# A change to a kernel

A Trainium2 kernel in raw Bass. Each change is traced through the code before it is run; then its result is given, and at the end why.

## The inputs

The reference program's inputs, by name, type and shape:

~~~text
x: float32 [8, 256, 512]
cond_2048: float32 [8, 512]
L0_cond_Wq: float32 [256, 256]
L0_cond_Wk: float32 [256, 256]
L0_cond_Wv: float32 [256, 256]
L0_cond_b: float32 [1]
L0_ffn_gate_W_packed: int32 [4096, 256]
L0_ffn_gate_scales: float32 [4096, 16]
L0_ffn_up_W_packed: int32 [4096, 256]
L0_ffn_up_scales: float32 [4096, 16]
L0_ffn_down_W_packed: int32 [512, 2048]
L0_ffn_down_scales: float32 [512, 128]
~~~

## The kernel

This version passes the check below. Parts that the changes do not touch are left out, as marked.

~~~python
from contextlib import ExitStack
import concourse.bass as bass
import numpy as np
from concourse import mybir
P = 128
B, C, T = 8, 256, 512
F = 4096
NHEAD, DH = 16, 16
CK = C // P
TT = T // P
BLOCK = 32
QUADS = NHEAD // 4
UNIT_HEADS = P // DH
HALF = 64
SLOTS = NHEAD // 2
SEED_ROW = 48
MAX_ROW = 51
STACK_ROWS = 53
SEED_Q = 1024.0
MASK_K = 32768.0
MAX_K = 16.0
SCORE_SCALE = DH ** -0.5
Y_SCALE = 64.0
W_SCALE = 64.0
I_SCALE = 64.0
CODE_SCALE = 2.0 ** 6
UNITS = F // P
GROUP = 4
CHUNKS = B * C // 512
STEPS = CHUNKS * UNITS
RING = 2 * GROUP
IN_RING = GROUP + 1
AHEAD_UNITS = 3
# ... lines 34 to 39 stand in the diff
STACK_DMAS = 10
MAX_DMAS = 2
def build(nc, x, mask, bias, wq, wk, wv, packed, scales, out):
    f32, f16, f8, u32 = mybir.dt.float32, mybir.dt.float16, mybir.dt.float8e4, mybir.dt.uint32
    ALU, ACT, AX = mybir.AluOpType, mybir.ActivationFunctionType, mybir.AxisListType
    ctx = ExitStack()
    with ctx:
        def sb(name, shape, dt):
            return ctx.enter_context(nc.sbuf_tensor(name, shape, dt))
        def ps(name, shape, dt):
            return ctx.enter_context(nc.psum_tensor(name, shape, dt))
        def sem(name):
            return ctx.enter_context(nc.semaphore(name))
# ... lines 53 to 73 stand in the diff
        v_half = wide[:, 2 * stack:2 * stack + 2 * v_words].rearrange(
            "p (u n c d) -> p u n c d", u=2, n=TT * UNIT_HEADS, c=2)
        parts = wide[:, 2 * stack + 2 * v_words:].rearrange("p (u n q) -> p u n q", u=2, q=T)
        qk = [[[parts[:, u, 2 * s + i, :] for i in range(2)] for u in range(2)] for s in range(2)]
        small = sb("small", [P, 2560], f32)
        x_in = small[:, 0:1024].rearrange("p (k t) -> p k t", k=CK)
        w_parts = [[small[:, 1024 + i * 512:1024 + (i + 1) * 512].bitcast(f16).rearrange(
            "p (e k o) -> p e k o", e=2, k=CK)[:, e] for e in range(2)] for i in range(3)]
        gelu = sb("gelu", [P, 2, T], f32)
        inter = sb("inter", [P, T], f32)
        av_sb = sb("av_sb", [P, T], f32)
        y_f = sb("y_f", [P, TT, 64], f32)
        y_rec = sb("y_rec", [P, TT, 4], f32)
        maxima = sb("maxima", [P, 2, 16], f32)
        max_rows = [sb("max_hi", [16, P], f16), sb("max_lo", [16, P], f16)]
        ident = sb("ident", [P, P], f32)
        any_key = sb("any_key", [P, B], f32)
        act_warm = sb("act_warm", [1, 1], f32)
# ... lines 92 to 98 stand in the diff
        mask_s = big[0:B, 4608:5120]
        any_b = big[0:B, 5120:5121]
        bias_b = big[0:B, 5121:5122]
        bias_s = big[0:B, 5122:5123]
        bias_hi = big[0:B, 5124:5125].bitcast(f16)[:, 0:1]
        bias_lo = big[0:B, 5125:5126]
        seed = big[0:B, 5632:5632 + 768].bitcast(f16).rearrange("b (r t) -> b r t", r=3)
        any_dram = nc.dram_tensor("any_keys", [B, 1], f32, kind="Internal").ap()
        seed_dram = nc.dram_tensor("seed_rows", [B, 3, T], f16, kind="Internal").ap()
# ... lines 108 to 117 stand in the diff
            return psum[:, 2 + r % 2 if j < LAST_SHARED else 4 + r, :]
        proj_in = [sem(f"proj_in{i}") for i in range(3)]
# ... lines 120 to 132 left out
        x_hi_s = sem("x_hi_s")
# ... lines 134 to 154 left out
        score_mm = sem("score_mm")
# ... lines 156 to 161 left out
        y_hi_s = sem("y_hi_s")
        y_lo_s = sem("y_lo_s")
        dq_in = [sem("dq_in0"), sem("dq_in1")]
        dq_step = sem("dq_step")
        w_f_s = sem("w_f_s")
        w_hi_s = sem("w_hi_s")
        w_lo_s = sem("w_lo_s")
# ... lines 169 to 174 stand in the diff
        inter_s = sem("inter_s")
        in_hi_s = sem("in_hi_s")
        in_lo_s = sem("in_lo_s")
        sum_mm = sem("sum_mm")
# ... lines 179 to 181 left out
        pool_spare = nc.gpsimd.alloc_register("pool_spare")
        block = ctx.enter_context(nc.Block())
# ... lines 184 to 205 left out
        def plan(g, first, last, shared):
            tile = AHEAD + sum(steps.split().count("m") for steps in PLAN[:g])
            for step in (SHARED_PLAN if shared else PLAN)[g].split():
# ... lines 209 to 218 left out
                if step == "m":
                    quad, at = 1 + tile // 16, tile % 16
# ... lines 221 to 242 left out
        def ffn(c):
            for u in range(UNITS * c, UNITS * (c + 1)):
                for step in ("G0", "G1", "G2", "G3", "U0", "U1", "U2", "U3"):
                    yield u, step, None
                if u >= GROUP and u % GROUP == 0:
# ... lines 248 to 259 stand in the diff
            for n, (b, g, step, _) in enumerate(steps):
                if step == "YN" and g == 0 and b >= SOLO and b % 2 == 0:
                    places = [m for m in range(n, len(steps)) if steps[m][2] == "|"]
                    ready.append(places[1] + 1)
# ... lines 264 to 269 stand in the diff
                for b, g, step, arg in span:
                    yield "attention", b, g, step, arg
# ... lines 272 to 279 left out
        def wait_from(eng, sem, value):
            if not isinstance(value, int) or value > 0:
                eng.wait_ge(sem, value)
        def wait_apart(eng, spare, sem, value):
            eng.wait_ge(sem, value)
            eng.reg_mov(spare, 0)
# ... lines 286 to 293 left out
        def load_x(sp, b):
            sp.dma_start(x_in, x[b].rearrange("(k p) t -> p k t", p=P)).then_inc(x_loaded, 16)
        def load_unit(sp, n):
            wait_from(sp, w_f_s, n - 1)
            sp.dma_start(dq_nibbles[:, n % 2, 1], packed[n]).then_inc(dq_in[n % 2], 16)
            sp.dma_start(dq_scales[:, n % 2],
                         scales[n].unsqueeze(1).broadcast_to([8, 16, WORDS])).then_inc(dq_in[n % 2], 16)
        def spill_unit(sp, n):
            sp.wait_ge(w_lo_s, n + 1)
            sp.dma_start(w_dram[n], w_ring[:, n % RING]).then_inc(w_out[n % RING], 16)
        def reload_unit(sp, n):
# ... lines 305 to 311 stand in the diff
                sp.dma_start(out[(4 * c + r) * P:(4 * c + r + 1) * P, :], acc[:, r, :]).then_inc(stored, 16)
        def load_rows(sp, c):
            wait_from(sp, stored, 64 * c)
            sp.dma_start(acc[:, :, :], x.rearrange("b (k p) t -> p (b k) t", p=P)[:, 4 * c:4 * c + 4, :]).then_inc(acc_in, 16)
# ... lines 316 to 319 left out
        def fill_half(eng, b, side, u, e):
# ... lines 321 to 328 left out
            eng.dma_start(k_stack[r + SEED_ROW:r + SEED_ROW + 3, side, slots, :],
                          seed_dram[b].unsqueeze(1).broadcast_to([3, 4, T])).then_inc(stack_in[u], 16)
        def fill_stack(sp, b, side, u, again):
            sp.wait_ge(qk_out[u], 64 * b + 64)
            if again:
                sp.wait_ge(score_mm, 32 * (b - 2) + 16 * u + 16)
# ... lines 335 to 340 left out
                    "e h (t q) -> e (h t) q", q=P), max_rows[i][:, :]).then_inc(max_in, 16)
# ... lines 342 to 348 stand in the diff
            if n >= RING:
# ... lines 350 to 360 stand in the diff
            done, nibbles = DQ_STEPS * n, dq_nibbles[:, n % 2]
            if k == 0:
                dve.wait_ge(dq_in[n % 2], 32 * (n // 2) + 32)
                nc.vector.tensor_scalar(nibbles[:, 0], nibbles[:, 1], 4, None,
# ... lines 365 to 376 stand in the diff
            load_x(sp, 0)
# ... lines 378 to 400 left out
            load_rows(sp, 0)
            for kind, b, g, step, arg in schedule():
                if kind == "ffn":
                    u, c = b, b // UNITS
# ... lines 405 to 411 stand in the diff
                            spill_unit(sp, n)
                    elif step == "U0" and c and u % UNITS == 1:
# ... lines 414 to 419 stand in the diff
                        load_x(sp, b + 2)
# ... lines 421 to 424 left out
                elif step == "G1":
# ... lines 426 to 431 stand in the diff
        def _(pool):
# ... lines 433 to 437 left out
            nc.gpsimd.memset(v_rows[:, :, :, DH:DH + 1], 1.0 / Y_SCALE).then_inc(fixed, 1)
            pool.wait_ge(fixed, 4)
            nc.gpsimd.memset(ident[:, :], 0.0).then_inc(ident_in, 1)
# ... lines 441 to 460 stand in the diff
                pool.wait_ge(av_done, kk - 2)
                wait_apart(pool, pool_spare, exp_done, 2 * kk + i + 1)
                nc.gpsimd.tensor_copy(p_half[:, half_slot(b, g, k), 0, :, i], p_new[:, i]).then_inc(p_hi_s, 1)
            def clear_v(u):
                wait_apart(pool, pool_spare, av_done, 16 * (HALVED - 1) + 8 * u + 8)
                nc.gpsimd.memset(v_slice(u)[:, :, 0, DH:32], 0.0).then_inc(v_cleared, 1)
                wait_apart(pool, pool_spare, v_cleared, u + 1)
                nc.gpsimd.memset(v_slice(u)[:, :, 0, DH:DH + 1], 1.0 / Y_SCALE).then_inc(v_summed, 1)
            x_low(0)
            def inter_low(u):
                wait_apart(pool, pool_spare, in_hi_s, u + 1)
                nc.gpsimd.tensor_tensor(in_lo[:, u % IN_RING, :], inter[:, :], in_hi[:, u % IN_RING, :],
                                        ALU.subtract).then_inc(in_lo_s, 1)
            for kind, b, g, step, arg in schedule():
                if kind == "ffn":
                    u = b
                    if step == "G1" and u:
# ... lines 478 to 483 stand in the diff
                    x_low(b + 1)
# ... lines 485 to 491 left out
        def _(act):
            def qk_part(b, side, u, first, bank):
# ... lines 494 to 499 left out
                scale = (1.0 if first else 1.0 / W_SCALE) if side else any_now[:, :]
                nc.scalar.activation(qk[side][u][0], bank, ACT.Copy, scale=scale).then_inc(qk_hi, 1)
            def v_part(b, u, first, scale):
# ... lines 503 to 505 left out
                if b >= HALVED:
                    nc.scalar.activation(v_slice(u)[:, :, 0, 0:DH],
                                         p_misc.rearrange("p (n d) -> p n d", d=DH),
                                         ACT.Copy, scale=scale).then_inc(v_hi_s, 1)
                    return
                nc.scalar.activation(v_rows[:, u, :, 0:DH], p_misc.rearrange("p (n d) -> p n d", d=DH),
                                     ACT.Copy, scale=scale).then_inc(v_ready, 1)
# ... lines 513 to 519 stand in the diff
                if not (first and g == 0):
                    act.wait_ge(max_in, 16 * MAX_DMAS * q)
                nc.scalar.activation(max_rows[0][:, :], p_misc[0:16, 0:P], ACT.Copy,
                                     scale=-1.0 / MAX_K).then_inc(max_hi_s, 1)
            act.dma_start(mask_all, mask[0].partition_broadcast(P)).then_inc(mask_in, 16)
            act.dma_start(mask_b, mask).then_inc(seed_in, 16)
            act.dma_start(bias_b, bias.partition_broadcast(B)).then_inc(seed_in, 16)
            act.wait_ge(warm_in, 1)
            nc.scalar.copy(act_warm[:, :], act_warm[:, :]).then_inc(act_own, 1)
# ... lines 529 to 544 left out
            def copy_av(q):
                act.wait_ge(av_done, 4 * q + 4)
                wait_from(act, y_t, q)
                nc.scalar.copy(av_sb[:, :], p_av).then_inc(av_out, 1)
# ... lines 549 to 555 stand in the diff
                if u >= IN_RING:
                    act.wait_ge(sum_mm, 4 * ((u - IN_RING) // GROUP + 1))
                nc.scalar.copy(in_hi[:, u % IN_RING, :], inter[:, :]).then_inc(in_hi_s, 1)
            for kind, b, g, step, arg in schedule():
                if kind == "ffn":
                    u = b
                    if step == "G0" and u:
                        inter_high(u - 1)
                    elif step == "G1" and AHEAD_UNITS <= u + AHEAD_UNITS - 1 < UNITS:
# ... lines 565 to 570 stand in the diff
                    k, i = int(step[1]), int(step[2])
                    act.wait_ge(score_mm, 8 * q + 2 * k + i + 1)
                    wait_from(act, av_done, 4 * q - 3 + k)
                    bank = score_bank(b, i)
                    if b >= HALVED:
                        n = 8 * (q - 4 * HALVED) + 2 * k + i
                        wait_from(act, p_lo_s, n - 1)
                        nc.scalar.activation(p_new[:, i], psum[:, bank:bank + 2, :], ACT.Exp,
                                             scale=SCORE_SCALE).then_inc(exp_done, 1)
                        continue
                    nc.scalar.activation(p_exp[:, k, :, i], psum[:, bank:bank + 2, :], ACT.Exp,
                                         scale=SCORE_SCALE).then_inc(exp_done, 1)
# ... lines 583 to 600 left out
        def _(dve):
# ... lines 602 to 658 left out
            for i in range(3):
                dve.wait_ge(wp_hi_s, i + 1)
                nc.vector.scalar_tensor_tensor(out=w_parts[i][1], in0=w_proj[i], scalar=W_SCALE, in1=w_parts[i][0],
                                               op0=ALU.mult, op1=ALU.subtract).then_inc(wp_lo_s, 1)
# ... lines 663 to 668 left out
            nc.vector.tensor_scalar(any_key[:, :], any_key[:, :], 1.0 / W_SCALE, None, ALU.mult).then_inc(dve_own, 1)
            dve.wait_ge(dve_own, 9)
            def inter_part(u):
# ... lines 672 to 678 stand in the diff
                dve.wait_ge(sum_mm, 4 * j + r + 1)
                if j % (UNITS // GROUP) == 0:
                    dve.wait_ge(acc_in, 16 * (j // (UNITS // GROUP)) + 16)
                else:
# ... lines 683 to 688 stand in the diff
                dve.wait_ge(av_done, kk - 2)
                slot = p_half[:, half_slot(b, g, k), :, :, i]
                nc.vector.tensor_tensor(slot[:, 1], p_new[:, i], slot[:, 0], ALU.subtract).then_inc(p_lo_s, 1)
            def v_low(b, u):
                dve.wait_ge(v_hi_s, 2 * (b - HALVED) + u + 1)
                nc.vector.scalar_tensor_tensor(out=v_slice(u)[:, :, 1, 0:DH],
                                               in0=p_misc.rearrange("p (n d) -> p n d", d=DH),
                                               scalar=1.0 / W_SCALE, in1=v_slice(u)[:, :, 0, 0:DH],
                                               op0=ALU.mult, op1=ALU.subtract).then_inc(v_ready, 1)
            late = None
            for kind, b, g, step, arg in schedule():
                if kind == "attention" and (step[0] == "S" and b >= HALVED or (b, step) == (B, "A2")):
                    if late:
                        p_low(*late)
                    late = (b, g, int(step[1]), int(step[2])) if step[0] == "S" else None
                if kind == "ffn":
                    u, n = b, b + AHEAD_UNITS
                    if step[0] == "G" and step[1] in "012" and n < UNITS:
                        decode(dve, n, int(step[1]))
                    elif step == "G3" and AHEAD_UNITS <= n - 1 < UNITS:
# ... lines 709 to 716 stand in the diff
                elif step == "m":
                    if b < SOLO:
                        reduce_maximum(*of_batch(b, arg[0]), arg[1])
                    elif arg[1] % 2:
                        reduce_pair(*of_batch(b, arg[0]), arg[1] - 1, 4)
# ... lines 722 to 734 left out
        def _(pe):
            def first_qk(side, u, bank):
                for k in range(CK):
                    last = nc.tensor.matmul(bank, w_proj[side][:, k, u * P:(u + 1) * P], x_in[:, k, :],
# ... lines 739 to 809 left out
            def product_v(b, g, k):
# ... lines 811 to 818 left out
                for e in range(2):
                    for i in range(2):
                        r = 64 * e + 32 * i
                        last = nc.tensor.matmul(p_av[r:r + 32, :], v_rows[:, *v_at(g, e, i, k), :],
                                                p_exp[:, k, e, i, :], start=(k == 0), stop=(k == TT - 1))
                last.then_inc(av_done, 1)
            def transpose_y(q):
                pe.wait_ge(av_out, q + 1)
                for t in range(TT):
                    last = nc.tensor.transpose(p_av[:, t * P:(t + 1) * P], av_sb[:, t * P:(t + 1) * P], ident[:, :])
# ... lines 829 to 838 left out
            pe.wait_ge(v_ready, 1)
            pe.wait_ge(ident_in, 2)
# ... lines 841 to 857 stand in the diff
            def gate(u, k):
                if k == 0:
                    if u % UNITS == 0:
                        pe.wait_ge(y_lo_s, 8 * (u // UNITS) + 8)
                    if u < UNITS:
                        pe.wait_ge(w_lo_s, u + 1)
# ... lines 864 to 882 stand in the diff
                    elif j < LAST_SHARED:
                        if r < 2:
                            pe.wait_ge((gelu_s, inter_s)[r], GROUP * j + GROUP + 1)
                        else:
# ... lines 887 to 905 stand in the diff
                    misc = (max_lo_s, q + 1)
                elif step[0] == "S":
                    scores(b, side, g, int(step[1]), int(step[2]))
                elif step == "m":
                    nb, ng = of_batch(b, arg[0])
# ... lines 911 to 924 left out
                elif step[0:2] in WORK and step[2] in "ab":
# ... lines 926 to 936 left out
                    else:
                        part = "QK".index(step[0])
                        project_qk(part, u, piece)
                        misc = (qk_lo, 4 * (b + 1) + 2 * u + part + 1)
def by_parity(a, axis):
    shape = a.shape
    a = a.reshape(*shape[:axis], shape[axis] // 256, 128, 2, *shape[axis + 1:])
    return a.swapaxes(axis + 1, axis + 2).reshape(shape)
def kernel(**inputs):
    import concourse.bacc as bacc
    import numpy as np
    from concourse.bass_utils import run_bass_kernel_spmd
# ... lines 949 to 957 stand in the diff
    arrays = {
        "x": by_parity(given["x"], 2),
# ... lines 960 to 976 left out
~~~

## The check

Each version is built for the chip and then run in the instruction-level simulator with its race detector on. The run must end, and the outputs must be finite and agree with the reference within bounds. A version can fail by a data race, a semaphore race, a deadlock, NaN or inf, wrong values, a read of memory that it has not written, or a refusal by the build. The simulator fills memory that was never written with NaN and refuses most reads of bytes that still belong to an earlier tile. The race detector takes semaphore waits and drains, with what follows from them, as order. Queue order serves between TensorE's matmuls and transposes, except in the row-tile case below; on another engine it does not order a compute instruction's write after an earlier compute instruction's read, whatever the distance. It also counts as data races, when nothing orders them, two engines on one PSUM bank and 32-partition quadrant, reads included; two matmuls from different row tiles of one tiling mode into one bank and quadrant; and two Pool instructions in which different Q7 cores both read or both write the same 16 partitions, the cores being counted from each operand's start partition. A wait on an engine's compute instruction covers its earlier compute instructions. Most reads of SBUF or PSUM bytes last written under another tensor's name are refused, padding included.

## Change 1, to the kernel above

~~~diff
--- before.py
+++ after.py
@@ -34,6 +34,13 @@
 LAST_CHUNK = (CHUNKS - 1) * UNITS
 LAST_SHARED = LAST_CHUNK // GROUP - 1
 SOLO = 2
+PAIRS = UNITS // 2
+PAIR_RING = 3
+BLOCKS = 7
+A11, A12, A22, S3, S4, S1, S2 = range(BLOCKS)
+B11, B21, B22, T1, T2, T3, T4 = range(BLOCKS)
+PRODUCTS = ((A11, B11), (S2, T2), (A12, B21), (S1, T1), (S3, T3), (S4, B22), (A22, T4))
+C11, C12, C21, C22 = range(4)
 HALVED = 4
 WORDS = 2 * P + 2 * P + 256
 DQ_STEPS = 3
@@ -53,21 +60,33 @@
         y_hi = sb("y_hi", [P, TT, 4 * C], f16)
         y_lo = sb("y_lo", [P, TT, 4 * C], f16)
         w_ring = sb("w_ring", [P, RING, 2, 2, WORDS], f16)
-        dq_nibbles = sb("dq_nibbles", [P, 2, 2, WORDS // 4], u32)
-        dq_scales = sb("dq_scales", [P, 2, WORDS], f32)
-        dq_size = sb("dq_size", [P, 2, WORDS // 4], u32)
-        dq_code = sb("dq_code", [P, 2, WORDS // 4], u32)
-        dq_w = sb("dq_w", [P, 2, WORDS], f32)
+        dq = sb("dq", [P, 4608], f32)
+        dq_scales = dq[:, 0:2 * WORDS].rearrange("p (n w) -> p n w", n=2)
+        dq_w = dq[:, 2 * WORDS:4 * WORDS].rearrange("p (e w) -> p e w", e=2)
+        dq_nibbles = dq[:, 4 * WORDS:5 * WORDS].bitcast(u32).rearrange("p (n e w) -> p n e w", n=2, e=2)
+        dq_size, dq_code = (dq[:, 5 * WORDS + i * WORDS // 2:5 * WORDS + (i + 1) * WORDS // 2].bitcast(u32).rearrange(
+            "p (e w) -> p e w", e=2) for i in range(2))
+        pair_w = dq[:, 0:2048].rearrange("p (u h w) -> p u h w", u=2, h=2)
+        s_sums = dq[:, 2048:3072].rearrange("p (n w) -> p n w", n=2)
+        s_half = dq[:, 3072:4096].bitcast(f16).rearrange("p (n a w) -> p n a w", n=2, a=2)
+        f_dram = nc.dram_tensor("w_whole", [UNITS, P, 2, 512], f32, kind="Internal").ap()
+        s_dram = nc.dram_tensor("w_sums", [PAIRS, P, 4, 2, 512], f16, kind="Internal").ap()
         w_dram = nc.dram_tensor("w_parts", [UNITS, P, 2, 2, WORDS], f16, kind="Internal").ap()
         big = sb("big", [P, 8192], f32)
         p_exp = big[:, :].rearrange("p (k e i q) -> p k e i q", k=TT, e=2, i=2)
         p_new = big[:, 0:2048].rearrange("p (n e q) -> p n e q", n=2, e=2)
         p_half = big[:, 2048:8192].bitcast(f16).rearrange("p (s c e i q) -> p s c e i q", s=3, c=2, e=2, i=2)
+        pair_c = big[:, 0:4096].rearrange("p (r m n t) -> p r m n t", r=2, m=2, n=4)
+        u2 = big[:, 4096:4608].rearrange("p (m t) -> p m t", m=2)
+        pair_in = [big[:, 4608 + i * 1536:6144 + i * 1536].bitcast(f16).rearrange("p (r w) -> p r w", r=PAIR_RING)
+                   for i in range(2)]
         acc = sb("acc", [P, 4, T], f32)
         stack = NHEAD * T
         wide = sb("wide", [P, 3 * stack], f16)
         q_stack = wide[:, 0:stack].rearrange("p (b s q) -> p b s q", b=2, q=T)
         k_stack = wide[:, stack:2 * stack].rearrange("p (b s q) -> p b s q", b=2, q=T)
+        fast_w = [store[:, 0:BLOCKS * 1024].rearrange("p (n a w) -> p n a w", n=BLOCKS, a=2) for store in (
+            dq[:, :].bitcast(f16), wide[:, 0:BLOCKS * 1024], wide[:, BLOCKS * 1024:2 * BLOCKS * 1024])]
         v_words = TT * NHEAD * 32
         v_rows = wide[:, 2 * stack:2 * stack + 2 * v_words].bitcast(f32).rearrange(
             "p (u n d) -> p u n d", u=2, n=TT * UNIT_HEADS)
@@ -92,7 +111,11 @@
         any_now = sb("any_now", [P, 1], f32)
         in_hi = sb("in_hi", [P, IN_RING, T], f16)
         in_lo = sb("in_lo", [P, IN_RING, T], f16)
-        x_parts = [sb("x_hi", [P, 2, T], f16), sb("x_lo", [P, 2, T], f16)]
+        x_halves = sb("x_halves", [P, 2, 2, T], f16)
+        x_parts = [x_halves[:, 0], x_halves[:, 1]]
+        t_parts = [small[:, 0:1024].bitcast(f16).rearrange("p (n t) -> p n t", n=8),
+                   x_halves[:, :].rearrange("p a k t -> p (a k t)").rearrange("p (n t) -> p n t", n=8)]
+        t_f = small[:, 1024:1536].rearrange("p (n k c) -> p n k c", n=4, k=2)
         w_proj = [big[:, 6400 + i * 512:6400 + (i + 1) * 512].rearrange("p (k o) -> p k o", k=CK) for i in range(3)]
         mask_all = big[:, 0:T]
         mask_b = big[0:B, 4096:4608]
@@ -108,10 +131,8 @@
         qk_dram = nc.dram_tensor("qk_parts", [2, 4, DH, UNIT_HEADS, T], f16, kind="Internal").ap()
         psum = ps("psum", [P, 8, 512], f32)
         p_av, p_misc = psum[:, 6, :], psum[:, 7, :]
-        def gate_bank(u):
-            return psum[:, 0 if u > LAST_CHUNK and u % 2 else 2, :]
-        def up_bank(u):
-            return psum[:, 1 if u > LAST_CHUNK and u % 2 else 3, :]
+        def part_bank(n):
+            return psum[:, n % 4, :]
         def score_bank(b, i):
             return 2 * i if b < SOLO else 0
         def out_bank(j, r):
@@ -169,6 +190,21 @@
         acc_in = sem("acc_in")
         w_out = [sem(f"w_out{i}") for i in range(RING)]
         w_in = [sem(f"w_in{i}") for i in range(RING)]
+        f_out = sem("f_out")
+        pair_w_in = sem("pair_w_in")
+        s_f_s = sem("s_f_s")
+        s_hi_s = sem("s_hi_s")
+        s_lo_s = sem("s_lo_s")
+        s_out = sem("s_out")
+        t_step = sem("t_step")
+        fast_in = [sem(f"fast_in{i}") for i in range(PAIR_RING)]
+        part_mm = sem("part_mm")
+        part_kept = sem("part_kept")
+        part_sum = sem("part_sum")
+        pair_gelu = sem("pair_gelu")
+        pair_inter = sem("pair_inter")
+        pair_hi = sem("pair_hi")
+        pair_lo = sem("pair_lo")
         gate_mm = sem("gate_mm")
         up_mm = sem("up_mm")
         gelu_s = sem("gelu_s")
@@ -248,12 +284,26 @@
                     for r in range(4):
                         for i in range(GROUP):
                             yield u, "D", (u // GROUP - 1, r, i)
-            if c == CHUNKS - 1:
-                for step in ("G0", "G1"):
-                    yield STEPS, step, None
-                for i in range(GROUP):
-                    for r in range(4):
-                        yield STEPS, "D", (STEPS // GROUP - 1, r, i)
+        def last_chunk():
+            late = []
+            for r in range(PAIRS):
+                for n in range(len(PRODUCTS)):
+                    for m in range(2):
+                        if late and (n, m) in ((0, 0), (1, 0), (2, 0)):
+                            yield r - 1, late.pop(0), None
+                        yield r, "product", (n, m)
+                late = ["gelu", "inter", "halves"]
+                if r % 2 == 0:
+                    for row in range(4):
+                        for i in range(GROUP):
+                            if i == 1 and late:
+                                yield r, late.pop(0), None
+                            yield r, "D", (LAST_SHARED + r // 2, row, i)
+            for step in late:
+                yield PAIRS - 1, step, None
+            for i in range(GROUP):
+                for row in range(4):
+                    yield PAIRS, "D", (STEPS // GROUP - 1, row, i)
         def schedule():
             steps = list(attention())
             ready = []
@@ -264,6 +314,10 @@
             for b, g, step, arg in steps[:ready[0]]:
                 yield "attention", b, g, step, arg
             for c in range(CHUNKS):
+                if c == CHUNKS - 1:
+                    for r, name, part in last_chunk():
+                        yield "fast", r, None, name, part
+                    return
                 rest = list(ffn(c))
                 span = steps[ready[c]:ready[c + 1]] if c < CHUNKS - 1 else []
                 left = sum(step == "|" for _, _, step, _ in span)
@@ -305,7 +359,67 @@
             group_free(sp, n)
             if n < UNITS + RING:
                 sp.wait_ge(w_out[n % RING], 16 * (UNITS // RING))
-            sp.dma_start(w_ring[:, n % RING], w_dram[n % UNITS]).then_inc(w_in[n % RING], 16)
+            if n < LAST_CHUNK:
+                sp.dma_start(w_ring[:, n % RING], w_dram[n % UNITS]).then_inc(w_in[n % RING], 16)
+            else:
+                sp.dma_start(w_ring[:, n % RING, :, :, 512:WORDS], w_dram[n % UNITS, :, :, :, 512:WORDS]).then_inc(
+                    w_in[n % RING], 16)
+        def spill_whole(sp, n):
+            sp.wait_ge(w_f_s, n + 1)
+            sp.dma_start(f_dram[n], dq_w[:, :, 0:512]).then_inc(f_out, 16)
+        def load_pair(sp, p):
+            if p == 0:
+                sp.wait_ge(w_lo_s, UNITS)
+            else:
+                sp.wait_ge(s_f_s, 4 * p)
+                sp.wait_ge(s_lo_s, 2 * p - 1)
+            sp.wait_ge(f_out, 16 * UNITS)
+            for i in range(2):
+                for h in range(2):
+                    sp.dma_start(pair_w[:, i, h].rearrange("p (e w) -> p e w", e=2),
+                                 f_dram[2 * p + i, :, :, 256 * h:256 * h + 256]).then_inc(pair_w_in, 16)
+        def spill_sums(sp, p, i):
+            sp.wait_ge(s_lo_s, 2 * p + i + 1)
+            sp.dma_start(s_dram[p, :, 2 * i:2 * i + 2], s_half).then_inc(s_out, 16)
+        def load_fast(sp, r):
+            if r == 0:
+                sp.wait_ge(s_f_s, 4 * PAIRS)
+            elif r < PAIR_RING:
+                sp.wait_ge(score_mm, 8 * 4 * B)
+            else:
+                sp.wait_ge(part_mm, len(PRODUCTS) * (r - PAIR_RING + 1))
+            sp.wait_ge(s_out, 32 * PAIRS)
+            slot = fast_w[r % PAIR_RING]
+            for block, n, h in ((A11, 2 * r, 0), (A12, 2 * r, 1), (A22, 2 * r + 1, 1)):
+                sp.dma_start(slot[:, block].rearrange("p a (e w) -> p (a e) w", e=2),
+                             w_dram[n, :, :, :, 256 * h:256 * h + 256].rearrange("p a e w -> p (a e) w")).then_inc(
+                                 fast_in[r % PAIR_RING], 16)
+            sp.dma_start(slot[:, S3:BLOCKS], s_dram[r]).then_inc(fast_in[r % PAIR_RING], 16)
+        def weight_sums(pool, p, n):
+            even, odd = pair_w[:, 0], pair_w[:, 1]
+            if n == 0:
+                wait_apart(pool, pool_spare, pair_w_in, 64 * p + 64)
+                nc.gpsimd.tensor_tensor(even[:, 0], even[:, 0], odd[:, 0], ALU.subtract).then_inc(s_f_s, 1)
+                wait_from(pool, s_lo_s, 2 * p)
+                wait_apart(pool, pool_spare, s_f_s, 4 * p + 1)
+                nc.gpsimd.tensor_tensor(s_sums[:, 1], odd[:, 1], even[:, 0], ALU.subtract).then_inc(s_f_s, 1)
+            else:
+                wait_apart(pool, pool_spare, s_f_s, 4 * p + 2)
+                nc.gpsimd.tensor_tensor(even[:, 1], even[:, 1], s_sums[:, 1], ALU.subtract).then_inc(s_f_s, 1)
+                nc.gpsimd.tensor_tensor(s_sums[:, 0], odd[:, 0], odd[:, 1], ALU.add).then_inc(s_f_s, 1)
+        def sums_of(i):
+            return s_sums if i else pair_w[:, 0]
+        def sums_hi(act, p, i):
+            act.wait_ge(s_f_s, 4 * p + 4)
+            wait_from(act, s_out, 16 * (2 * p + i))
+            nc.scalar.activation(s_half[:, :, 0], sums_of(i), ACT.Copy, scale=CODE_SCALE * W_SCALE).then_inc(s_hi_s, 1)
+        def sums_lo(dve, p, i):
+            dve.wait_ge(s_hi_s, 2 * p + i + 1)
+            nc.vector.scalar_tensor_tensor(out=s_half[:, :, 1], in0=sums_of(i), scalar=CODE_SCALE * W_SCALE,
+                                           in1=s_half[:, :, 0], op0=ALU.mult, op1=ALU.subtract).then_inc(s_lo_s, 1)
+        def sums_turn(u):
+            w = u - UNITS
+            return (w // 3, w % 3) if 0 <= w < 3 * PAIRS else (PAIRS, 0) if w == 3 * PAIRS else (None, None)
         def store_rows(sp, c):
             for r in range(4):
                 sp.wait_ge(acc_add, 4 * ((c + 1) * UNITS // GROUP - 1) + r + 1)
@@ -342,7 +456,8 @@
         def weight_f(pool, n):
             pool.wait_ge(dq_step, DQ_STEPS * n + DQ_STEPS)
             wait_from(pool, w_lo_s, n)
-            nc.gpsimd.tensor_tensor(dq_w[:, :, :], dq_code[:, :, :].bitcast(f8),
+            wait_from(pool, f_out, 16 * n)
+            nc.gpsimd.tensor_tensor(dq_w, dq_code.bitcast(f8),
                                     dq_scales[:, n % 2].unsqueeze(1).broadcast_to([P, 2, WORDS]),
                                     ALU.mult).then_inc(w_f_s, 1)
         def weight_hi(act, n):
@@ -350,11 +465,11 @@
                 group_free(act, n)
                 act.wait_ge(w_out[n % RING], 16 * (n // RING))
             act.wait_ge(w_f_s, n + 1)
-            nc.scalar.activation(w_ring[:, n % RING, 0], dq_w[:, :, :], ACT.Copy,
+            nc.scalar.activation(w_ring[:, n % RING, 0], dq_w, ACT.Copy,
                                  scale=CODE_SCALE * W_SCALE).then_inc(w_hi_s, 1)
         def weight_lo(dve, n):
             dve.wait_ge(w_hi_s, n + 1)
-            nc.vector.scalar_tensor_tensor(out=w_ring[:, n % RING, 1], in0=dq_w[:, :, :], scalar=CODE_SCALE * W_SCALE,
+            nc.vector.scalar_tensor_tensor(out=w_ring[:, n % RING, 1], in0=dq_w, scalar=CODE_SCALE * W_SCALE,
                                            in1=w_ring[:, n % RING, 0], op0=ALU.mult,
                                            op1=ALU.subtract).then_inc(w_lo_s, 1)
         def decode(dve, n, k):
@@ -365,12 +480,12 @@
                                         ALU.logical_shift_left).then_inc(dq_step, 1)
             elif k == 1:
                 dve.wait_ge(dq_step, done + 1)
-                nc.vector.tensor_scalar(dq_size[:, :, :], nibbles, 2, 0x1C1C1C1C, ALU.logical_shift_right,
+                nc.vector.tensor_scalar(dq_size, nibbles, 2, 0x1C1C1C1C, ALU.logical_shift_right,
                                         ALU.bitwise_and).then_inc(dq_step, 1)
             else:
                 dve.wait_ge(dq_step, done + 2)
                 wait_from(dve, w_f_s, n)
-                nc.vector.scalar_tensor_tensor(out=dq_code[:, :, :], in0=nibbles, scalar=0x80808080, in1=dq_size[:, :, :],
+                nc.vector.scalar_tensor_tensor(out=dq_code, in0=nibbles, scalar=0x80808080, in1=dq_size,
                                                op0=ALU.bitwise_and, op1=ALU.bitwise_or).then_inc(dq_step, 1)
         @block.sync
         def _(sp):
@@ -405,7 +520,7 @@
                     if step == "G0" and u < STEPS:
                         if u + AHEAD_UNITS + 1 < UNITS:
                             load_unit(sp, u + AHEAD_UNITS + 1)
-                        if UNITS <= u + GROUP - 1 < STEPS:
+                        if UNITS <= u + GROUP - 1 < LAST_CHUNK + GROUP:
                             reload_unit(sp, u + GROUP - 1)
                     elif step == "U2" and u + AHEAD_UNITS - 1 < UNITS:
                         for n in range(0 if u == 0 else u + AHEAD_UNITS - 1, u + AHEAD_UNITS):
@@ -414,6 +529,28 @@
                         store_rows(sp, c - 1)
                     elif step == "G2" and c and u % UNITS == 2:
                         load_rows(sp, c)
+                    elif step == "U3" and u + AHEAD_UNITS < UNITS:
+                        spill_whole(sp, u + AHEAD_UNITS)
+                    elif step == "G1" and u == LAST_CHUNK - 8:
+                        load_fast(sp, 0)
+                    elif step == "G1" and sums_turn(u)[1] == 0 and sums_turn(u)[0] < PAIRS:
+                        load_pair(sp, sums_turn(u)[0])
+                    elif step == "G3" and sums_turn(u)[1] == 0 and sums_turn(u)[0] > 0:
+                        spill_sums(sp, sums_turn(u)[0] - 1, 1)
+                    elif step == "G3" and sums_turn(u)[1] == 2:
+                        spill_sums(sp, sums_turn(u)[0], 0)
+                elif kind == "fast":
+                    if (b, step, arg) == (0, "product", (0, 0)):
+                        for r in (1, 2):
+                            load_fast(sp, r)
+                    elif step == "product" and arg == (0, 0) and PAIR_RING <= b + 2 < PAIRS and b > 0:
+                        load_fast(sp, b + 2)
+                    if step == "product" and arg == (1, 0) and 2 * b + 4 < UNITS:
+                        for n in (2 * b + 4, 2 * b + 5):
+                            reload_unit(sp, LAST_CHUNK + n)
+                    if step == "product" and arg == (0, 1) and b == 1:
+                        store_rows(sp, CHUNKS - 2)
+                        load_rows(sp, CHUNKS - 1)
                 elif step == "X":
                     if b + 2 < B:
                         sp.wait_ge(x_lo_s, b + 2)
@@ -426,6 +563,8 @@
                     fill_stack(sp, b + 1, 1 - b % 2, 1, b > 0)
                 elif step in ("L2", "L3") and b < SOLO:
                     load_unit(sp, int(step[1]))
+                elif step in ("h0", "h1", "h2") and b < SOLO:
+                    spill_whole(sp, int(step[1]))
             store_rows(sp, CHUNKS - 1)
             sp.wait_ge(stored, 64 * CHUNKS)
         @block.gpsimd
@@ -441,20 +580,49 @@
             pool.wait_ge(ident_in, 1)
             nc.gpsimd.affine_select(out=ident[:, :], in_=ident[:, :], compare_op=ALU.not_equal, fill=1.0, base=0,
                                     pattern=[[-1, P]], channel_multiplier=1).then_inc(ident_in, 1)
+            def quad_of(y, g):
+                return y[:, :, g // 2 * P:g // 2 * P + P].rearrange(
+                    "p t (e l c) -> p t e l c", e=2, l=2)[:, :, :, g % 2, :]
             def split_y(b, g):
                 q = 4 * b + g
-                hi, lo = (y[:, :, b % 4 * C + g // 2 * P:b % 4 * C + g // 2 * P + P].rearrange(
-                    "p t (e l c) -> p t e l c", e=2, l=2)[:, :, :, g % 2, :] for y in (y_hi, y_lo))
-                f = y_f[:, :, :].rearrange("p t (e c) -> p t e c", e=2)
                 if b >= 4:
                     pool.wait_ge(up_mm, UNITS * (b // 2 - 1))
                 wait_apart(pool, pool_spare, y_norm, q + 1)
+                if b == B - 1:
+                    split_sums(q, g)
+                    return
+                hi, lo = (quad_of(y[:, :, b % 4 * C:b % 4 * C + C], g) for y in (y_hi, y_lo))
+                f = y_f[:, :, :].rearrange("p t (e c) -> p t e c", e=2)
                 nc.gpsimd.tensor_copy(hi, f).then_inc(y_hi_s, 1)
                 wait_apart(pool, pool_spare, y_hi_s, q + 1)
                 nc.gpsimd.tensor_tensor(lo, f, hi, ALU.subtract).then_inc(y_lo_s, 1)
+            def split_sums(q, g):
+                done = 8 * g
+                f12, f22 = (y_f[:, i:i + 2].rearrange("p t (e c) -> p t e c", e=2) for i in (0, 2))
+                t = [t_f[:, i].rearrange("p t (e c) -> p t e c", e=2) for i in range(4)]
+                b11, b21, b22 = ([quad_of(y[:, k:k + 2, n * C:n * C + C], g) for y in (y_hi, y_lo)]
+                                 for k, n in ((0, 2), (2, 2), (2, 3)))
+                sums = t_f.rearrange("p n k (e c) -> p (n k) e c", e=2)
+                t_hi, t_lo = (quad_of(part, g) for part in t_parts)
+                nc.gpsimd.tensor_tensor(t[0], f12, b11[0], ALU.subtract).then_inc(t_step, 1)
+                nc.gpsimd.tensor_tensor(t[2], f22, f12, ALU.subtract).then_inc(t_step, 1)
+                wait_apart(pool, pool_spare, t_step, done + 1)
+                nc.gpsimd.tensor_tensor(t[0], t[0], b11[1], ALU.subtract).then_inc(t_step, 1)
+                nc.gpsimd.tensor_copy(b22[0], f22).then_inc(t_step, 1)
+                wait_apart(pool, pool_spare, t_step, done + 3)
+                nc.gpsimd.tensor_tensor(t[1], f22, t[0], ALU.subtract).then_inc(t_step, 1)
+                wait_apart(pool, pool_spare, t_step, done + 5)
+                nc.gpsimd.tensor_tensor(t[3], b21[0], t[1], ALU.subtract).then_inc(t_step, 1)
+                nc.gpsimd.tensor_tensor(b22[1], f22, b22[0], ALU.subtract).then_inc(t_step, 1)
+                wait_apart(pool, pool_spare, t_step, done + 6)
+                nc.gpsimd.tensor_tensor(t[3], t[3], b21[1], ALU.add).then_inc(t_step, 1)
+                wait_apart(pool, pool_spare, t_step, done + 8)
+                nc.gpsimd.tensor_copy(t_hi, sums).then_inc(y_hi_s, 1)
+                wait_apart(pool, pool_spare, y_hi_s, q + 1)
+                nc.gpsimd.tensor_tensor(t_lo, sums, t_hi, ALU.subtract).then_inc(y_lo_s, 1)
             def x_low(b):
                 pool.wait_ge(x_hi_s, b + 1)
-                nc.gpsimd.tensor_tensor(x_parts[1][:, :, :], x_in, x_parts[0][:, :, :],
+                nc.gpsimd.tensor_tensor(x_parts[1], x_in, x_parts[0],
                                         ALU.subtract).then_inc(x_lo_s, 1)
             def p_high(b, g, k, i):
                 kk = 4 * (4 * b + g) + k
@@ -478,6 +646,15 @@
                         inter_low(u - 1)
                     elif step == "U0" and u + AHEAD_UNITS < UNITS:
                         weight_f(pool, u + AHEAD_UNITS)
+                    elif step in ("G2", "U2") and sums_turn(u)[1] == 1:
+                        weight_sums(pool, sums_turn(u)[0], step == "U2")
+                elif kind == "fast":
+                    if (b, step, arg) == (0, "product", (1, 0)):
+                        inter_low(LAST_CHUNK - 1)
+                    elif step == "halves":
+                        wait_apart(pool, pool_spare, pair_hi, b + 1)
+                        nc.gpsimd.tensor_tensor(pair_in[1][:, b % PAIR_RING], pair_c[:, b % 2, 1].rearrange("p n t -> p (n t)"),
+                                                pair_in[0][:, b % PAIR_RING], ALU.subtract).then_inc(pair_lo, 1)
                 elif step == "YN":
                     split_y(*((b, g - 1) if g else (b - 1, 3)))
                 elif step == "XH":
@@ -513,7 +690,7 @@
             def x_high(b):
                 act.wait_ge(x_loaded, 16 * b + 16)
                 wait_from(act, v_proj, 2 * b)
-                nc.scalar.copy(x_parts[0][:, :, :], x_in).then_inc(x_hi_s, 1)
+                nc.scalar.copy(x_parts[0], x_in).then_inc(x_hi_s, 1)
             def max_part(b, g, first):
                 q = 4 * b + g
                 act.wait_ge(max_t, q + 1)
@@ -549,7 +726,7 @@
             def gelu_part(u):
                 act.wait_ge(gate_mm, u + 1)
                 wait_from(act, inter_s, u - 1)
-                nc.scalar.activation(gelu[:, u % 2, :], gate_bank(u), ACT.Gelu_apprx_tanh,
+                nc.scalar.activation(gelu[:, u % 2, :], psum[:, 2, :], ACT.Gelu_apprx_tanh,
                                      scale=1.0 / (Y_SCALE * W_SCALE)).then_inc(gelu_s, 1)
             def inter_high(u):
                 act.wait_ge(inter_s, u + 1)
@@ -565,6 +742,29 @@
                         weight_hi(act, u + AHEAD_UNITS - 1)
                     elif step == "G3":
                         gelu_part(u)
+                    elif step == "G2" and sums_turn(u)[1] == 2:
+                        sums_hi(act, sums_turn(u)[0], 0)
+                    elif step == "U3" and sums_turn(u)[1] == 2:
+                        sums_hi(act, sums_turn(u)[0], 1)
+                    continue
+                if kind == "fast":
+                    c = pair_c[:, b % 2]
+                    if (b, step, arg) == (0, "product", (0, 0)):
+                        inter_high(LAST_CHUNK - 1)
+                    elif step == "product" and arg == (0, 1):
+                        act.wait_ge(part_mm, len(PRODUCTS) * b + 1)
+                        wait_from(act, pair_lo, b - 1)
+                        nc.scalar.copy(c[:, :, C11], part_bank(len(PRODUCTS) * b).rearrange(
+                            "p (m t) -> p m t", m=2)).then_inc(part_kept, 1)
+                    elif step == "gelu":
+                        act.wait_ge(part_sum, len(PRODUCTS) * b + len(PRODUCTS))
+                        nc.scalar.activation(c[:, 0], c[:, 0], ACT.Gelu_apprx_tanh,
+                                             scale=1.0 / (Y_SCALE * W_SCALE)).then_inc(pair_gelu, 1)
+                    elif step == "halves":
+                        act.wait_ge(pair_inter, b + 1)
+                        if b >= PAIR_RING:
+                            act.wait_ge(sum_mm, 4 * (LAST_SHARED + 1 + (b - PAIR_RING) // 2 + 1))
+                        nc.scalar.copy(pair_in[0][:, b % PAIR_RING], c[:, 1].rearrange("p n t -> p (n t)")).then_inc(pair_hi, 1)
                     continue
                 q, first = 4 * b + g, b == 0
                 if step[0] == "S":
@@ -672,7 +872,7 @@
                 dve.wait_ge(gelu_s, u + 1)
                 dve.wait_ge(up_mm, u + 1)
                 wait_from(dve, in_lo_s, u)
-                nc.vector.scalar_tensor_tensor(out=inter[:, :], in0=up_bank(u),
+                nc.vector.scalar_tensor_tensor(out=inter[:, :], in0=psum[:, 3, :],
                                                scalar=I_SCALE / (Y_SCALE * W_SCALE),
                                                in1=gelu[:, u % 2, :], op0=ALU.mult, op1=ALU.mult).then_inc(inter_s, 1)
             def add_rows(j, r):
@@ -683,6 +883,20 @@
                     dve.wait_ge(acc_add, 4 * (j - 1) + r + 1)
                 nc.vector.scalar_tensor_tensor(out=acc[:, r, :], in0=out_bank(j, r), scalar=1.0 / (I_SCALE * W_SCALE),
                                                in1=acc[:, r, :], op0=ALU.mult, op1=ALU.add).then_inc(acc_add, 1)
+            def sum_part(r, n):
+                c, at = pair_c[:, r % 2], len(PRODUCTS) * r
+                bank = part_bank(at + n).rearrange("p (m t) -> p m t", m=2)
+                dve.wait_ge(part_mm, at + n + 1)
+                if n == 1:
+                    dve.wait_ge(part_kept, r + 1)
+                    wait_from(dve, part_sum, at)
+                    nc.vector.tensor_tensor(u2, bank, c[:, :, C11], ALU.add).then_inc(part_sum, 1)
+                    return
+                dve.wait_ge(part_sum, at + {2: 1, 3: 2, 4: 3, 5: 5, 6: 6}[n])
+                if n == 4:
+                    nc.vector.tensor_tensor(c[:, :, C21], bank, u2, ALU.add).then_inc(part_sum, 1)
+                dst, src = {2: (C11, C11), 3: (C12, None), 4: (C22, C12), 5: (C12, C12), 6: (C21, C21)}[n]
+                nc.vector.tensor_tensor(c[:, :, dst], bank, u2 if src is None else c[:, :, src], ALU.add).then_inc(part_sum, 1)
             def p_low(b, g, k, i):
                 kk = 4 * (4 * b + g) + k
                 dve.wait_ge(p_hi_s, 2 * (kk - 16 * HALVED) + i + 1)
@@ -709,8 +923,22 @@
                         weight_lo(dve, n - 1)
                     elif step == "U3":
                         inter_part(u)
+                    elif step == "U0" and sums_turn(u)[1] == 2:
+                        sums_lo(dve, sums_turn(u)[0], 0)
+                    elif step == "G3" and sums_turn(u)[1] == 0 and sums_turn(u)[0] > 0:
+                        sums_lo(dve, sums_turn(u)[0] - 1, 1)
                     elif step == "D" and arg[2] == GROUP - 1:
                         add_rows(arg[0], arg[1])
+                elif kind == "fast":
+                    if step == "D" and arg[2] == GROUP - 1:
+                        add_rows(arg[0], arg[1])
+                    elif step == "product" and arg[0] and arg[1]:
+                        sum_part(b, arg[0])
+                    elif step == "inter":
+                        c = pair_c[:, b % 2]
+                        dve.wait_ge(pair_gelu, b + 1)
+                        nc.vector.scalar_tensor_tensor(out=c[:, 1], in0=c[:, 1], scalar=I_SCALE / (Y_SCALE * W_SCALE),
+                                                       in1=c[:, 0], op0=ALU.mult, op1=ALU.mult).then_inc(pair_inter, 1)
                 elif step == "any":
                     if b < B - 1:
                         nc.vector.tensor_copy(any_now[:, :], any_key[:, b + 1:b + 2]).then_inc(any_set, 1)
@@ -841,17 +1069,15 @@
             transpose_maxima(0, 0)
             for n in range(AHEAD):
                 early_tile(1, n)
-            def three_products(dst, u, cols, k):
+            def three_products(dst, u, m, k):
                 w, c = w_ring[:, u % RING], u // UNITS % 2
-                cols = slice(cols + k // 2 * P, cols + k // 2 * P + P)
+                cols = slice((k // 2 * 2 + m) * P, (k // 2 * 2 + m) * P + P)
                 hi, lo = (y[:, k, 512 * c:512 * c + 512] for y in (y_hi, y_lo))
                 nc.tensor.matmul(dst, w[:, 0, k % 2, cols], hi, start=(k == 0), stop=False)
                 nc.tensor.matmul(dst, w[:, 0, k % 2, cols], lo, start=False, stop=False)
                 return nc.tensor.matmul(dst, w[:, 1, k % 2, cols], hi, start=False, stop=(k == TT - 1))
             def wait_bank(u, used, freed):
-                if u > LAST_CHUNK:
-                    wait_from(pe, freed, u - 1)
-                elif u > GROUP and u % GROUP == 1:
+                if u > GROUP and u % GROUP == 1:
                     pe.wait_ge(acc_add, 4 * (u // GROUP - 1) + used + 3)
                 else:
                     wait_from(pe, freed, u)
@@ -864,19 +1090,22 @@
                     else:
                         pe.wait_ge(w_in[u % RING], 16 * (u // RING - UNITS // RING) + 16)
                     wait_bank(u, 0, gelu_s)
-                last = three_products(gate_bank(u), u, 0, k)
+                last = three_products(psum[:, 2, :], u, 0, k)
                 if k == TT - 1:
                     last.then_inc(gate_mm, 1)
             def up(u, k):
                 if k == 0:
                     wait_bank(u, 1, inter_s)
-                last = three_products(up_bank(u), u, 2 * P, k)
+                last = three_products(psum[:, 3, :], u, 1, k)
                 if k == TT - 1:
                     last.then_inc(up_mm, 1)
             def down(j, r, i):
                 u = GROUP * j + i
-                if r == 0:
+                if r == 0 and j <= LAST_SHARED:
                     pe.wait_ge(in_lo_s, u + 1)
+                elif r == 0:
+                    pe.wait_ge(w_in[u % RING], 16 * (u // RING - UNITS // RING) + 16)
+                    pe.wait_ge(pair_lo, (u - LAST_CHUNK) // 2 + 1)
                 if i == 0:
                     if j > LAST_SHARED:
                         pe.wait_ge(acc_add, 4 * (j - 1) + r + 1)
@@ -887,19 +1116,58 @@
                             pe.wait_ge(acc_add, 4 * j + r - 1)
                 slot = u % RING - u % 2
                 w_hi, w_lo = (w_ring[:, slot:slot + 2, p, u % 2, 4 * P:4 * P + 256] for p in range(2))
-                dst, rows, s = out_bank(j, r), slice(r * P, (r + 1) * P), u % IN_RING
-                nc.tensor.matmul(dst, in_hi[:, s, rows], w_hi, start=(i == 0), stop=False)
-                nc.tensor.matmul(dst, in_hi[:, s, rows], w_lo, start=False, stop=False)
-                last = nc.tensor.matmul(dst, in_lo[:, s, rows], w_hi, start=False, stop=(i == GROUP - 1))
+                dst, rows = out_bank(j, r), slice(r * P, (r + 1) * P)
+                if j <= LAST_SHARED:
+                    v_hi, v_lo = (v[:, u % IN_RING, rows] for v in (in_hi, in_lo))
+                else:
+                    n = (u - LAST_CHUNK) // 2 % PAIR_RING
+                    v_hi, v_lo = (v[:, n, T * (u % 2):T * (u % 2) + T][:, rows] for v in pair_in)
+                nc.tensor.matmul(dst, v_hi, w_hi, start=(i == 0), stop=False)
+                nc.tensor.matmul(dst, v_hi, w_lo, start=False, stop=False)
+                last = nc.tensor.matmul(dst, v_lo, w_hi, start=False, stop=(i == GROUP - 1))
                 if i == GROUP - 1:
                     last.then_inc(sum_mm, 1)
+            def product(r, n, m):
+                t = len(PRODUCTS) * r + n
+                if m == 0:
+                    if n == 0:
+                        pe.wait_ge(fast_in[r % PAIR_RING], 64 * (r // PAIR_RING) + 64)
+                    if t < 2:
+                        pe.wait_ge(y_lo_s, 4 * B)
+                    elif t < 4:
+                        pe.wait_ge((gelu_s, inter_s)[t - 2], LAST_CHUNK)
+                    elif (t - 4) % len(PRODUCTS) == 0:
+                        pe.wait_ge(part_kept, (t - 4) // len(PRODUCTS) + 1)
+                    else:
+                        q, k = divmod(t - 4, len(PRODUCTS))
+                        pe.wait_ge(part_sum, len(PRODUCTS) * q + {1: 1, 2: 2, 3: 3, 4: 5, 5: 6, 6: 7}[k])
+                block, moving = PRODUCTS[n]
+                dst = part_bank(t)[:, C * m:C * m + C]
+                for k in range(2):
+                    w = [fast_w[r % PAIR_RING][:, block, a, (2 * k + m) * P:(2 * k + m + 1) * P] for a in range(2)]
+                    if moving >= T1:
+                        y = [part[:, 2 * (moving - T1) + k] for part in t_parts]
+                    else:
+                        col = (3 if moving == B22 else 2) * C
+                        y = [part[:, k + (0 if moving == B11 else 2), col:col + C] for part in (y_hi, y_lo)]
+                    nc.tensor.matmul(dst, w[0], y[0], start=(k == 0), stop=False)
+                    nc.tensor.matmul(dst, w[0], y[1], start=False, stop=False)
+                    last = nc.tensor.matmul(dst, w[1], y[0], start=False, stop=(k == 1))
+                if m == 1:
+                    last.then_inc(part_mm, 1)
             misc = None
             for kind, b, g, step, arg in schedule():
                 if kind == "ffn":
                     if step == "D":
                         down(*arg)
-                    elif b < STEPS:
+                    else:
                         (gate if step[0] == "G" else up)(b, int(step[1]))
+                    continue
+                if kind == "fast":
+                    if step == "D":
+                        down(*arg)
+                    elif step == "product":
+                        product(b, *arg)
                     continue
                 q, side = 4 * b + g, b % 2
                 if step == "any":
@@ -949,9 +1217,9 @@
     given = {k: np.asarray(v) for k, v in inputs.items()}
     def ffn_units(gate, up, down):
         r = gate.shape[0] // 2
-        g, u = (a.reshape(2, r, F // P, P).transpose(2, 1, 0, 3).reshape(F // P, r, 2 * P) for a in (gate, up))
+        gu = np.stack([a.reshape(2, r, F // P, P).transpose(2, 1, 0, 3) for a in (gate, up)], axis=3).reshape(F // P, r, 4 * P)
         d = down.reshape(F // 256, r, 2, 256).transpose(0, 2, 1, 3).reshape(F // P, r, 256)
-        return np.ascontiguousarray(np.concatenate([g, u, d], axis=2))
+        return np.ascontiguousarray(np.concatenate([gu, d], axis=2))
     gate_w, up_w = (by_parity(given[f"L0_ffn_{n}_W_packed"], 0).T for n in ("gate", "up"))
     gate_s, up_s = (by_parity(given[f"L0_ffn_{n}_scales"], 0).T for n in ("gate", "up"))
     down_w, down_s = (by_parity(given[f"L0_ffn_down_{n}"], 0).T for n in ("W_packed", "scales"))
~~~

### Trace

1. Hunks in order.
 - Constants: Strassen-Winograd block numbers, PAIRS = 16, PAIR_RING = 3.
 - Decode buffers are merged into `dq` [P, 4608] f32. `pair_w`, `s_sums`, `s_half` and `fast_w[0]` alias it. `f_dram` and `s_dram` are new.
 - `big` gains `pair_c`, `u2`, `pair_in`; `wide` gains `fast_w[1]` and `fast_w[2]`; `x_halves` and `small` gain `t_parts` and `t_f`.
 - `part_bank` is n % 4 in PSUM. Fifteen semaphore names are added.
 - `last_chunk()` replaces `ffn(3)`; `reload_unit` loads only the down columns for n >= 96.
 - SP, Pool, ACT and DVE get sum-building steps at u = 32..80 and "fast" steps.
 - `split_y` branches for b == 7. PE `down` gets a `w_in` wait, and `product` is new.
 - The host packs gate and up interleaved.

2. Layout of `dq`, WORDS = 768: scales 0:1536, dq_w 1536:3072, nibbles 3072:3840, size 3840:4224, code 4224:4608. pair_w is 0:2048, s_sums 2048:3072, s_half 3072:4096, fast_w[0] 0:3584. Are old readers finished before `load_pair(0)`? It waits `w_lo_s` 32 and `f_out` 512, so decode, halves and spills are all over. Closed.

3. Sums, pair p. S3 = even0 - odd0, S2 = odd1 - S3, S4 = even1 - S2, S1 = odd0 + odd1, counts 4p+1..4p+4. Is s_sums overwritten while DVE still reads the last pair? `wait_from(pool, s_lo_s, 2 * p)` precedes the S2 write. `load_pair` waits `s_lo_s` 2p-1, which covers pair_w[:, 0]. s_half is guarded by `s_out` 16*(2p+i). For p = 15, `spill_sums(15, 1)` comes at u = 80 and `load_fast(0)` at u = 88 waits `s_out` 512. These orders hold.

4. T sums. T1 = f12 - B11, T3 = f22 - f12, T2 = f22 - T1, and t[3] = B21 - T2, which is -T4. `t_step` runs 1..8 per quad; the waits done+1, 3, 5, 6, 8 match their producers. The last addition in `sum_part` adds the negated product, so C21 has the right sign.

5. `sum_part` for r: u2 is count 1, C11 2, C12 3, C21 4, C22 5, C12 6, C21 7. The in-place waits {2:1, 3:2, 4:3, 5:5, 6:6} each cover the operand needed. Bank t % 4 is freed by t-4 through {1:1, 2:2, 3:3, 4:5, 5:6, 6:7}, and k = 0 through `part_kept`. For t = 2 and 3, `gelu_s` and `inter_s` 96 free banks 2 and 3. Does the second half's `start` spoil the first half of the bank? The Trainium skill says the flag clears bits, not data, and m = 0 has ended by then. Closed.

6. `pair_c` is reused at r after `pair_lo` r-1. `pair_in` has three slots; for b = 3, `halves` waits `sum_mm` 4*25, which is D24, issued in r = 2. For b = 15 it needs D30, issued in r = 14. No cycle appears here.

7. Fast weights: four DMAs give 64 per load, PE waits 64*(r//3)+64, and the next load of a slot waits `part_mm` 7*(r-2). Slots 1 and 2 wait `score_mm` 256, all scores. The w_dram writes were waited on by SP in the reloads n = 32..39. Closed.

8. Now the down weights of the last chunk. Formerly `gate(u, 0)` waited on `w_in[u % RING]` for every u of the last chunk, and all four units of a group were gated before its D steps. The gates of units 96..127 are gone, and the replacement in `down` is `elif r == 0: pe.wait_ge(w_in[u % RING], ...)`, one unit per call.
 The operand is `slot = u % RING - u % 2`, then `w_ring[:, slot:slot + 2, p, u % 2, 512:768]`: two units' slots in each matmul. Does one wait cover both?

9. By hand: D24, first call r = 0, i = 0, u = 96. `w_in[0]` must reach 16*(12-4)+16 = 144: eight loads n = 32, 40, ..., 88 give 128, and n = 96 gives 144. The matmul then reads ring slots 0 and 1. Slot 1 holds unit 97, written by `reload_unit(97)` with `w_in[1]`. PE first waits on `w_in[1]` for that load at i = 1, after the u = 96 matmuls.
 Could another wait order that load? SP issues 96 before 97, yet the Trainium skill says completion is not FIFO per issuing engine, and only the completion semaphore shows that data has landed. No printed wait on another engine takes `w_in`. `pair_lo` and `sum_mm` descend from compute, not from this load. The DMA write of unit 97 and the PE read of slot 1 are therefore unordered on every schedule. That is a data race, even if the load landed long ago in time.

10. Are all the units loaded? `ffn` now ends at u = 95. At G0, `reload_unit(sp, u + GROUP - 1)` gives 98 at u = 95. The fast steps load 2b+4 and 2b+5, starting with 100 and 101 at b = 0. Unit 99 is loaded by no printed line; formerly u = 96 did it.
 Consequence: `down(24, 0, 3)` waits `w_in[3]` >= 144, while loads 35..91 give 128. The next load on that semaphore is 107 at b = 3, but SP would first have to pass `group_free` for 104 at b = 2. The body of `group_free` is left out; even if it let SP through, 107 would only supply the wrong weights. If it waits on D24, as ring reuse needs, PE and SP block each other. This comes at u = 99, after the matmuls of u = 96.

11. Remaining places. D23 waits `in_lo_s` up to 96, supplied by the fast (0,0) and (1,0) steps. `store_rows(2)` and `load_rows(3)` at b = 1 precede D24's add. `spill_whole` for units 0..2 hangs on steps h0..h2, whose yields are left out; that is not judged.

12. Ranking: the first fault met is the read of slot 1 at u = 96, with only unit 96's load waited for; it is certain and comes three units before PE would stall on unit 99. The algebra and the aliasing of `dq` close. The version is expected to fail with a data race on `w_ring`; the missing load of unit 99 would otherwise end in a hang.

Verdict before the run: it fails with a data race (chance of passing: 3 in 100).

### Result

The version deadlocked.

~~~text
DeadlockException: Deadlock detected!
simulate(): machine quiescent with 18 timeline(s) still parked — deadlock:
  core 0 I-15680: parked on SemWait { wait: SyncWait { sync_type: semaphore, id: 167, ant_name: Some("w_in3"), wait_mode: sem_ge_imm, wait_value: Some(144), wait_reg: None }, receive_overhead_ns: 12 }
  core 0 I-2522: parked on SemWait { wait: SyncWait { sync_type: semaphore, id: 187, ant_name: Some("pair_hi"), wait_mode: sem_ge_imm, wait_value: Some(3), wait_reg: None }, receive_overhead_ns: 35 }
  core 0 I-4718: parked on SemWait { wait: SyncWait { sync_type: semaphore, id: 186, ant_name: Some("pair_inter"), wait_mode: sem_ge_imm, wait_value: Some(3), wait_reg: None }, receive_overhead_ns: 8 }
[cut]
~~~

## Trying a fix

Step 10 found it: no line loads unit 99, so PE parks on `w_in3` at 144. `pair_inter` 3 and `pair_hi` 3 are ACT and Pool behind DVE's D24 addition; the list is cut. Step 9's unordered read of the partner slot is mended too.

~~~diff
--- before.py
+++ after.py
@@ -542,4 +542,5 @@
                 elif kind == "fast":
                     if (b, step, arg) == (0, "product", (0, 0)):
+                        reload_unit(sp, LAST_CHUNK + GROUP - 1)
                         for r in (1, 2):
                             load_fast(sp, r)
@@ -1105,5 +1106,7 @@
                     pe.wait_ge(in_lo_s, u + 1)
                 elif r == 0:
-                    pe.wait_ge(w_in[u % RING], 16 * (u // RING - UNITS // RING) + 16)
+                    if i % 2 == 0:
+                        for n in (u, u + 1):
+                            pe.wait_ge(w_in[n % RING], 16 * (n // RING - UNITS // RING) + 16)
                     pe.wait_ge(pair_lo, (u - LAST_CHUNK) // 2 + 1)
                 if i == 0:
~~~

Unit 99 now brings `w_in[3]` to 144 before D24, and its slot was last read by D22, issued at u = 92. Each even unit of a group waits for both slots that its matmuls read. Units 100 to 127 keep their places, and each pair is issued before its D steps. No space is added. The risk is a race or wrong value in the fast products that the deadlock hid, or a left-out line of `group_free` or the h steps. Chance of passing: 80 in 100.

The patched version passed the check.

The run confirms that both waits are met and that no race or wrong value follows; the patched version was not run on a chip. The added `reload_unit` cures the deadlock and takes back nothing of the change. The two-unit wait had no run of its own: "Step 9's unordered read" is not shown to be unordered, so that hunk may add order not needed.

## Why change 1 failed

The rule comes from the code: a wait that no instruction can satisfy holds its engine for ever. Before the change, `G0` of u = 96 issued the ninth load on that ring slot through `reload_unit(sp, u + GROUP - 1)`, and `gate(u, 0)` took its wait. The new bound `< LAST_CHUNK + GROUP` would still admit the index, but `last_chunk()` removes the iteration that produced it. The load of unit 107 would also bring `w_in[3]` to 144, but SP must first pass `group_free` for unit 104. The body of `group_free` is left out, so that it holds SP there is inferred; the deadlock agrees with it. A chip would hang too: the Trainium skill's page "Debugging Trainium Hangs" names unsatisfiable semaphore waits as a cause.

The trace in hindsight. Step 10 reached the cause. Step 12 ranked it below step 9's race, which the printed message does not report.

Step 9 called the read of slot 1 unordered "on every schedule" and, besides the `w_in` waits, considered only `pair_lo` and `sum_mm`. It skipped PE's own `pe.wait_ge(fast_in[r % PAIR_RING], ...)`. For r = 2 that wait precedes D24, and `load_fast(sp, 2)` is issued on SP after `reload_unit(97)`. Both transfers have 128-partition shapes, so k = 16. Data writes of two DMAs are not ordered even within one ring, but the page "DMA: Bandwidth & Descriptors" says each engine's semaphore increment lands after all that engine's earlier writes; its non-FIFO warning concerns a later DMA on fewer engines. Unit 97 has therefore likely landed by then.

The failing run does show that the detector accepted this order here: PE had passed the read of slot 1 before it parked on `w_in3`, and the run ended in a deadlock, not in a race; the patched version waits for both units, so it lacks the doubtful read. The missing load of unit 99 was certain and deserved first place.

To carry over. When a change cuts the tail off a loop that prefetches ahead, list every index the removed iterations loaded and match each remaining wait value against the loads still issued. Before calling a DMA read unordered, check the reader's waits on later DMAs of the same queue and their engine counts.
